# A change to a kernel

A Trainium2 kernel in raw Bass. Each change is traced through the code before it is run; then its result is given, and at the end why.

## The inputs

From the reference program:

~~~python
kernel_name = 'mk_lm_tower_d4_tok_ids768_r4_a88902'
~~~

The reference program's inputs, by name, type and shape:

~~~text
x: int32 [16, 128]
L0_tok_token_emb_table: float32 [119547, 192]
L0_tok_token_type_emb_table: float32 [2, 192]
L0_tok_full_position_emb_table: float32 [128, 192]
L0_attn_Wq: float32 [192, 192]
L0_attn_bq: float32 [192]
L0_attn_Wk: float32 [192, 192]
L0_attn_bk: float32 [192]
L0_attn_Wv: float32 [192, 192]
L0_attn_bv: float32 [192]
L0_ffn_router_w: float32 [16, 192]
L0_ffn_w1: float32 [192, 3072]
L0_ffn_w2: float32 [3072, 192]
L1_attn_norm_w: float32 [192]
L1_attn_norm_b: float32 [192]
L1_attn_in_w: float32 [768, 192]
L1_attn_conv_w: float32 [384, 4]
L1_attn_conv_b: float32 [384]
L1_attn_xproj_w: float32 [44, 384]
L1_attn_dt_w: float32 [384, 12]
L1_attn_dt_b: float32 [384]
L1_attn_A_log: float32 [384, 16]
L1_attn_D: float32 [384]
L1_attn_out_w: float32 [192, 384]
L1_ffn_Wr: float32 [8, 192]
L1_ffn_W1: float32 [8, 768, 192]
L1_ffn_b1: float32 [8, 768]
L1_ffn_W2: float32 [8, 192, 768]
L1_ffn_b2: float32 [8, 192]
L1_ffn_sW1: float32 [768, 192]
L1_ffn_sb1: float32 [768]
L1_ffn_sW2: float32 [192, 768]
L1_ffn_sb2: float32 [192]
L2_attn_w_qkv: float32 [576, 192]
L2_attn_b_qkv: float32 [576]
L2_attn_w_proj: float32 [192, 192]
L2_attn_b_proj: float32 [192]
L2_ffn_P: float32 [8, 192, 16]
L2_ffn_C: float32 [8, 64, 16]
L2_ffn_W1: float32 [8, 64, 16, 32]
L2_ffn_b1: float32 [8, 64, 32]
L2_ffn_W2: float32 [8, 64, 32, 16]
L2_ffn_b2: float32 [8, 64, 16]
L2_ffn_G1: float32 [128, 64]
L2_ffn_g1b: float32 [64]
L2_ffn_G2: float32 [64, 192]
L2_ffn_g2b: float32 [192]
L3_attn_w_qkv: float32 [192, 2304]
L3_attn_scale: float32 [12]
L3_attn_w_out: float32 [768, 192]
L3_attn_b_out: float32 [192]
L3_ffn_switch_w: float32 [192, 8]
L3_ffn_switch_b: float32 [8]
L3_ffn_w1: float32 [8, 192, 768]
L3_ffn_b1: float32 [8, 768]
L3_ffn_w2: float32 [8, 768, 192]
L3_ffn_b2: float32 [8, 192]
~~~

## The kernel

This version passes the check below. Parts that the changes do not touch are left out, as marked.

~~~python
from contextlib import ExitStack
import concourse.bass as bass
from concourse import mybir
# ... lines 4 to 9 stand in the diff
ACT = mybir.ActivationFunctionType
AX = mybir.AxisListType
P = 128
NB = 16
D = 192
DC = 96
NG = 4
GS = NB // NG
GT = GS * P
T = NB * P
LN_EPS = 1e-5
BIG = 3.0e38
RND = 1.5 * 2.0 ** 23
LN2_HI, LN2_LO = 0.693359375, -2.12194440e-4
class Chain:
    def __init__(self, eng, sem):
        self.eng, self.sem, self.base, self.n = eng, sem, 0, 0
    def round(self, i, per_round, before=0):
        assert self.n == before
        self.base, self.n = before + i * per_round, 0
        self.per_round = per_round
    def end_round(self, before=0):
        assert self.n == self.per_round, self.n
        self.n = before
    def after(self, rounds):
        self.base, self.n = rounds * self.per_round, 0
    def step(self, ins):
        self.n += 1
        ins.then_inc(self.sem, 1)
        self.eng.wait_ge(self.sem, self.base + self.n)
class Stage:
    def __init__(self, nc, name):
        self.nc, self.name, self.ctx, self.sems = nc, name, ExitStack(), []
    def __enter__(self):
        self.ctx.__enter__()
        return self
    def __exit__(self, *a):
        self.ctx.__exit__(*a)
# ... lines 48 to 50 left out
    def sb(self, name, shape, dt=F32):
        return self.ctx.enter_context(self.nc.sbuf_tensor(f"{self.name}_{name}", shape, dt))
    def psum(self, name, shape, dt=F32):
        return self.ctx.enter_context(self.nc.psum_tensor(f"{self.name}_{name}", shape, dt))
    def sem(self, name):
        self.sems.append(self.nc.alloc_semaphore(f"{self.name}_{name}"))
        return self.sems[-1]
    def block(self):
        return self.ctx.enter_context(self.nc.Block())
def along(ap, axis, shape):
    return ap.unsqueeze(axis).to_broadcast(shape)
def embed_stage(nc, m, a):
    with Stage(nc, "emb") as s:
        ids = s.sb("ids", [P, NB], I32)
# ... lines 65 to 84 left out
        def _(pool):
            pool.wait_ge(ids_in, 16)
            for b in range(NB):
                nc.gpsimd.indirect_dma_start(
                    m.h[:, b, :], None, a["table"],
                    bass.IndirectOffsetOnAxis(ap=ids[:, b:b + 1], axis=0)).then_inc(rows_in, 16)
# ... lines 91 to 96 left out
        def _(v):
# ... lines 98 to 100 left out
            nc.vector.tensor_scalar(sep[:], ids_f[:], 102.0, None, ALU.is_equal).then_inc(sep_ready, 1)
            v.wait_ge(seg_ready, 1)
            for t in range(2):
                c.step(nc.vector.tensor_scalar(seg_is[:, t, :], counts[:, 0:NB], float(t), None, ALU.is_equal))
            v.wait_ge(rows_in, 16 * NB)
            v.wait_ge(consts_in, 80)
            c.step(nc.vector.tensor_tensor(m.h[:], m.h[:], along(pos[:], 1, [P, NB, D]), ALU.add))
# ... lines 108 to 119 left out
def exp_steps(nc, c, x, n, p, bits):
# ... lines 121 to 130 left out
def norm_stage(nc, m, a, name, src=None, router=None, n_routes=0, affine=None, want_xn=False, add_src=False):
    src = m.h if src is None else src
    with Stage(nc, name) as s:
# ... lines 134 to 145 left out
        if affine is not None:
            gain = s.sb("gain", [P, D])
            shift = s.sb("shift", [P, D])
# ... lines 149 to 159 left out
        def _(sp):
            if router is not None:
                sp.dma_start(wr[:], a[router]).then_inc(w_in, 16)
            if affine is not None:
                sp.dma_start(gain[:], a[affine[0]]).then_inc(w_in, 16)
                sp.dma_start(shift[:], a[affine[1]]).then_inc(w_in, 16)
# ... lines 166 to 228 left out
        def _(act):
            act.wait_ge(var_ready, 1)
            nc.scalar.activation(std[:], var[:], ACT.Sqrt).then_inc(std_ready, 1)
            with act.Fori(0, NG // 2) as i:
                for k in range(2):
# ... lines 234 to 237 left out
                    nc.scalar.activation(cols[k][:], turned[k][0:DC], ACT.Copy).then_inc(cols_ready[k], 1)
                if router is not None:
                    for k in range(2):
                        g = 2 * i + k
                        act.wait_ge(cols_routed[k], i + 1)
                        nc.scalar.activation(
                            m.logits[:, bass.ds(g * GS, GS), 0:n_routes],
                            route_ps[k][:, 0:GS * n_routes].rearrange("p (t e) -> p t e", e=n_routes),
                            ACT.Copy).then_inc(logits_kept[k], 1)
        @block.gpsimd
        def _(pool):
            with pool.Fori(0, NG // 2) as i:
                for k in range(2):
                    g = 2 * i + k
                    if want_xn:
                        pool.wait_ge(rows_ready[k], i + 1)
                        nc.gpsimd.tensor_copy(m.xn[:, bass.ds(g * GS, GS), :], rows[k][:]).then_inc(rows_kept[k], 1)
                    pool.wait_ge(cols_ready[k], i + 1)
                    nc.gpsimd.tensor_copy(m.xt[:, :, bass.ds(g * GT, GT)], cols[k][:]).then_inc(cols_kept[k], 1)
# ... lines 257 to 264 left out
def gate_stage(nc, m, a, name, E, top, tie, soft_first, bias=None, keep_probs=False, keep_rank=False):
    with Stage(nc, name) as s:
# ... lines 267 to 271 left out
        whole, part, bits = s.sb("whole", [P, NB, E]), s.sb("part", [P, NB, E]), s.sb("bits", [P, NB, E], I32)
        work = s.sb("work", [P, 2, NB, E, E])
        tie_sb = s.sb("tie", [P, E, E])
        bias_sb = s.sb("bias", [P, E])
# ... lines 276 to 279 left out
        def _(sp):
            sp.dma_start(tie_sb[:], a[tie]).then_inc(tie_in, 16)
            if bias:
                sp.dma_start(bias_sb[:], a[bias]).then_inc(tie_in, 16)
# ... lines 284 to 312 left out
def experts_stage(nc, m, a, name, tiles, func, w1, w2):
    E, NT = len(tiles), sum(tiles)
    NUP = 3
    assert NT % NUP == 0
    with Stage(nc, name) as s:
# ... lines 318 to 324 left out
        cleared = s.sem("cleared")
# ... lines 326 to 329 left out
        def _(sp):
# ... lines 331 to 333 left out
            sp.dma_start(place, fresh).then_inc(cleared, 16)
            sp.wait_ge(cleared, 16)
        @block.gpsimd
        def _(pool):
            with pool.Fori(0, NG) as g:
                pool.wait_ge(up_ready, g * NT)
                nc.gpsimd.tensor_copy(xg[:], m.xt[:, :, bass.ds(g * GT, GT)]).then_inc(xg_ready, 1)
# ... lines 341 to 367 left out
        def _(act):
            act.wait_ge(w_in, 32)
            act.sem_inc(h_ready, NUP)
# ... lines 371 to 395 left out
def grouped_stage(nc, m, a):
    with Stage(nc, "gr") as s:
# ... lines 398 to 443 left out
        back = [s.sem(f"back{b}") for b in range(NB)]
# ... lines 445 to 448 left out
        def _(sp):
# ... lines 450 to 466 left out
            for b in range(NB):
                sp.dma_start(brought[:, b], o_rows[b]).then_inc(back[b], 16)
        @block.gpsimd
        def _(pool):
# ... lines 471 to 475 left out
            for x in xs:
                nc.gpsimd.memset(x[DC:KX], 1.0).then_inc(cleared, 1)
            pool.wait_ge(cleared, 2)
# ... lines 479 to 490 left out
            for i in range(NT3):
# ... lines 492 to 496 left out
                nc.gpsimd.tensor_copy(w1c[i % 2].rearrange("k c f p -> k (c f p)"),
                                      w1[:, bass.ds(e, 1), :].rearrange("k a c -> k (a c)")).then_inc(w1_ready, 1)
# ... lines 499 to 503 left out
                nc.gpsimd.tensor_copy(w2c[i % 2][:].rearrange("p f d -> p (f d)"),
                                      w2[:, bass.ds(e, 1), :].rearrange("p a c -> p (a c)")).then_inc(w2_ready, 1)
# ... lines 506 to 508 left out
        def _(pe):
# ... lines 510 to 529 left out
            def turn(i):
# ... lines 531 to 557 left out
            pe.wait_ge(split, 1)
            flat = [x[:].rearrange("p e t -> p (e t)") for x in (picked_bf, ahead)]
# ... lines 560 to 585 left out
        def _(act):
# ... lines 587 to 597 left out
            for i in range(NT3):
                if i >= 2:
                    act.wait_ge(dn_ready, i - 1)
                for half, (f0, f1) in enumerate(((0, 4), (4, F3))):
                    act.wait_ge(up_ready, 2 * i + half + 1)
                    nc.scalar.activation(ht[i % 2][:, f0:f1, :].rearrange("p f t -> p (f t)"),
                                         up[i % 2 * 2 + half][:, 0:(f1 - f0) * P], ACT.Relu).then_inc(h_ready, 1)
# ... lines 605 to 607 left out
        def _(v):
# ... lines 609 to 611 left out
            def flat(x):
                return x.rearrange("p e t -> p (e t)")
# ... lines 614 to 622 left out
            v.sem_inc(split, 1)
# ... lines 624 to 632 left out
            for k in range(2):
# ... lines 634 to 637 left out
                v.sem_inc(placed, 1)
# ... lines 639 to 642 left out
            v.sem_inc(tiles_known, 1)
# ... lines 644 to 666 left out
            v.wait_ge(cleared, 2)
# ... lines 668 to 676 left out
            for b in range(NB):
                v.wait_ge(back[b], 16)
# ... lines 679 to 683 left out
H0, HD0 = 12, 16
HG, HJ = 3, 4
def retention_stage(nc, m, a, scratch):
    with Stage(nc, "ret") as s:
# ... lines 688 to 705 left out
        back = s.sb("back", [P, NB, D])
        q_ps, k_ps, kv_ps = (s.psum(n, [P, 512]) for n in ("q_ps", "k_ps", "kv_ps"))
        sc = s.psum("sc", [P, HJ, 512])
        o_ps = s.psum("o_ps", [P, 512])
        w_in, xs_ready, proj_ready = s.sem("w_in"), s.sem("xs_ready"), s.sem("proj_ready")
        qkv_ready, sc_ready, ret_ready = s.sem("qkv_ready"), s.sem("sc_ready"), s.sem("ret_ready")
# ... lines 712 to 717 left out
        def _(sp):
# ... lines 719 to 721 left out
            with sp.Fori(0, NB) as b:
                sp.wait_ge(normed, b + 1)
                sp.dma_start(scratch[bass.ds(b, 1)].rearrange("b h s d -> s (b h) d"), o[:]).then_inc(stored, 16)
# ... lines 725 to 728 left out
        def _(pool):
            with pool.Fori(0, NB) as b:
                pool.wait_ge(proj_ready, b)
                nc.gpsimd.tensor_copy(xs[:], m.xt[:, :, bass.ds(b * P, P)]).then_inc(xs_ready, 1)
        @block.tensor
        def _(pe):
# ... lines 735 to 747 left out
            def scores(b):
                pe.wait_ge(qkv_ready, b + 1)
                pe.wait_ge(ret_ready, b)
                for g in range(HG):
                    for j in range(HJ):
                        at = slice(32 * j, 32 * j + HD0)
                        last = nc.tensor.matmul(sc[:, j, g * P:(g + 1) * P], k[at, g, :], q[at, g, :],
                                                start=True, stop=True)
                last.then_inc(sc_ready, 1)
# ... lines 757 to 789 left out
        def _(v):
            c = Chain(v, dve)
            v.wait_ge(w_in, 16 * 8)
            def biased(b, par):
# ... lines 794 to 797 left out
                nc.vector.tensor_tensor(kv[par][:], kv_ps[:, 0:2 * D], bkv[:], ALU.add).then_inc(qkv_ready, 1)
            def sequence(b, par, more=True):
                c.round(b, 9)
                v.wait_ge(sc_ready, b + 1)
# ... lines 802 to 811 left out
                heads = [P, H0, HD0]
                c.step(nc.vector.tensor_tensor(o[:], o_ps[:, 0:D].rearrange("p (h d) -> p h d", d=HD0),
                                               kv[par][:, 0:D].rearrange("p (h d) -> p h d", d=HD0), ALU.add))
                nc.vector.tensor_reduce(rs[:], o[:], AX.X, ALU.add).then_inc(rs_ready, 1)
# ... lines 816 to 818 left out
                nc.vector.tensor_reduce(rsq[:], sq[:], AX.X, ALU.add).then_inc(rsq_ready, 1)
# ... lines 820 to 824 left out
                nc.vector.tensor_tensor(o[:], o[:], along(rs[:], 2, heads), ALU.mult).then_inc(normed, 1)
# ... lines 826 to 839 left out
def switch_stage(nc, m, a):
    with Stage(nc, "sw") as s:
# ... lines 842 to 916 left out
        def _(pe):
# ... lines 918 to 927 left out
            def turn(e):
# ... lines 929 to 967 left out
        def _(act):
            act.wait_ge(turned, 1)
            nc.scalar.activation(p_col[:], col_ps[0:NB, 0:P], ACT.Copy).then_inc(copied, 1)
# ... lines 971 to 980 left out
        def _(v):
            c = Chain(v, dve)
            full, flat = [P, NB, E7], [P, NB, D]
# ... lines 984 to 1040 left out
HT = SM // ET
# ... lines 1042 to 1048 left out
NBLK = SM // EB
# ... lines 1050 to 1053 left out
        self.eng, self.sem, self.n = eng, sem, 0
# ... lines 1055 to 1060 left out
    def step(self, ins):
        self.need(self.mark(ins))
# ... lines 1063 to 1078 left out
def codes_stage(nc, m, a):
    with Stage(nc, "cod") as s:
# ... lines 1081 to 1144 left out
        def _(pe):
# ... lines 1146 to 1198 left out
            def unit(g, k, j):
# ... lines 1200 to 1207 left out
                half, code = f // NBLK, f % NBLK
                nc.tensor.matmul(gate[u % BANKS][:], sel_g[:, code, :], wt[g % 2][:, 2 * sub + half, :],
                                 start=True, stop=True).then_inc(gate_ready, 1)
            def down(step):
                g, k = step // STEPS, step % STEPS
                half = k // HT
# ... lines 1214 to 1244 left out
            for g in range(NG):
                for k in range(STEPS):
# ... lines 1247 to 1251 left out
                    if g + 1 < NG:
                        turn = prep_turn(g + 1)
# ... lines 1254 to 1276 left out
        def _(act):
# ... lines 1278 to 1306 left out
            def keep_comb(n):
# ... lines 1308 to 1310 left out
                nc.scalar.activation(comb_t[:, n % 2, :], comb[:], ACT.Copy).then_inc(comb_kept, 1)
            def unit(g, k, j):
# ... lines 1313 to 1317 left out
                nc.scalar.activation(hp[step % HOLD][:, j, :], up[u % BANKS][:], ACT.Gelu_apprx_tanh,
                                     bias=b1[:, sub * HT + f:sub * HT + f + 1]).then_inc(h_ready, 1)
# ... lines 1320 to 1346 left out
            for g in range(NG):
                for k in range(STEPS):
# ... lines 1349 to 1355 left out
                    if g + 1 < NG:
                        turn = prep_turn(g + 1)
                        if 5 <= k < 7:
                            keep(turn + Z_AT + k - 5, z_half(k - 5), misc[:])
                        if k == 7:
                            act.wait_ge(misc_kept, turn + Z_AT + 2)
# ... lines 1362 to 1381 left out
        def _(v):
            own = Own(v, dve)
            full = [P, SS, SM]
            maxed, cleared, found, chosen, inverted = ([0] * GS for _ in range(5))
            def rest_z(g):
# ... lines 1387 to 1389 left out
                nc.vector.tensor_tensor(z_rest, z, z_part[0][:], ALU.subtract).then_inc(z_rest_ready, 1)
            def low_z(g):
                v.wait_ge(z_mid, g + 1)
                nc.vector.tensor_tensor(z_part[2][:], z_rest, z_part[1][:], ALU.subtract).then_inc(z_low, 1)
# ... lines 1394 to 1397 left out
            def shift(g, t):
# ... lines 1399 to 1401 left out
                nc.vector.tensor_tensor(ex[:, cols, :], lg[:, cols, :], along(best[:, cols, 0], 2, full),
                                        ALU.subtract).then_inc(shifted, 1)
# ... lines 1404 to 1409 left out
            def weights(g, t):
                own.need(found[t])
                v.wait_ge(exped, g + 1)
                cols = tile_cols(t)
                chosen[t] = own.mark(nc.vector.scalar_tensor_tensor(ex[:, cols, :], lg[:, cols, :], -0.99 * BIG,
                                                                    ex[:, cols, :], ALU.is_lt, ALU.mult))
# ... lines 1416 to 1425 left out
            def rest_w(g, t):
                v.wait_ge(w_high, GS * g + t + 1)
                nc.vector.tensor_tensor(by_block(t), by_block(t), part_of(0, t), ALU.subtract).then_inc(w_rest, 1)
            def low_w(g, t):
                v.wait_ge(w_mid, GS * g + t + 1)
                nc.vector.tensor_tensor(part_of(2, t), by_block(t), part_of(1, t), ALU.subtract).then_inc(w_low, 1)
# ... lines 1432 to 1446 left out
            nc.vector.tensor_tensor(w1_part[2], w1, w1_part[1], ALU.subtract).then_inc(w1_split, 1)
# ... lines 1448 to 1469 left out
            nc.vector.tensor_tensor(b2_part[2][:], b2, b2_part[1][:], ALU.subtract).then_inc(b2_ready, 1)
# ... lines 1471 to 1531 left out
def mamba_stage(nc, m, a):
    NIT = ROUNDS_M * DS
    with Stage(nc, "mam") as s:
# ... lines 1535 to 1759 left out
        def _(act):
            def keep_pre(c, bank, ready, kept, n):
                act.wait_ge(ready, n + 1)
                nc.scalar.activation(u_pre[:, c, :, PAD:PAD + P], by_seq(bank), ACT.Copy).then_inc(kept, 1)
            def keep_u(r, c, bank, ready, kept, n):
                act.wait_ge(ready, n + 1)
                nc.scalar.activation(u[r % 2][:, c, :], bank, ACT.Silu, bias=conv_b[:, c:c + 1]).then_inc(kept, 1)
            def keep_dbl(r, bank, ready, kept, n):
                act.wait_ge(ready, n + 1)
                nc.scalar.activation(dbl[:], bank, ACT.Copy).then_inc(dbl_kept, 1)
                nc.scalar.activation(c_part[r % 2][:], bank[0:CP, :], ACT.Copy).then_inc(kept, 1)
            def keep_dt(r, c, bank, ready, kept, n):
                act.wait_ge(ready, n + 1)
                nc.scalar.activation(delta[r % 2][:, c, :], bank, ACT.Relu, bias=dt_b[:, c:c + 1])
                nc.scalar.activation(soft[:, c, :], bank, ACT.Abs, bias=dt_b[:, c:c + 1]).then_inc(kept, 1)
            def mid_c(r):
# ... lines 1776 to 1779 left out
                nc.scalar.activation(c_part[r % 2][rows, :], c_rest[rows, :], ACT.Copy).then_inc(c_mid_ready, 1)
            def exp_of_soft(r):
                nc.scalar.activation(soft, soft, ACT.Exp, scale=-1.0).then_inc(exp_soft, 1)
            def log_of_soft(r):
                act.wait_ge(exp_soft, r + 1)
                nc.scalar.activation(soft, soft, ACT.Ln, bias=1.0).then_inc(soft_ready, 1)
# ... lines 1786 to 1788 left out
            def decays(it, c):
# ... lines 1790 to 1792 left out
                if n == 0:
                    act.wait_ge(cleared, MC * r + c + 1)
                    act.wait_ge(delta_ready, r + 1)
                nc.scalar.activation(live(da[:, c, :], r % 2), live(delta[r % 2][:, c, :], r % 2), ACT.Exp,
                                     scale=decay[:, c, n:n + 1]).then_inc(exp_ready, 1)
# ... lines 1798 to 1840 left out
        def _(v):
# ... lines 1842 to 1853 left out
            def weight(it):
# ... lines 1855 to 1857 left out
                nc.vector.tensor_tensor(x[:], x[:], along(c_ps[:], 1, [P, MC, MT]), ALU.mult).then_inc(weighted, 1)
# ... lines 1859 to 1870 left out
            for c in range(MC):
                clear(c, 0).then_inc(cleared, 1)
            for r in range(ROUNDS_M):
                for n in range(DS):
# ... lines 1875 to 1877 left out
                    if n == DS - 1 and r + 1 < ROUNDS_M:
                        v.wait_ge(scanned, MC * (it + 1))
                        for c in range(MC):
                            clear(c, 1 - r % 2).then_inc(cleared, 1)
# ... lines 1882 to 1894 left out
HP = H3 // 2
# ... lines 1896 to 1900 left out
def attention_stage(nc, m, a):
    BH = 3
    with Stage(nc, "att") as s:
# ... lines 1904 to 1908 left out
        scale = s.sb("scale", [P, HP])
# ... lines 1910 to 1916 left out
        down = [s.sb(f"down{i}", [P, H3]) for i in range(2)]
# ... lines 1918 to 1935 left out
        heads = [P, H3, P]
# ... lines 1937 to 1942 left out
        def _(pool):
            def logits(b):
# ... lines 1945 to 1948 left out
                nc.gpsimd.tensor_tensor(x, along(se[b % NRING][:], 1, heads), cut, ALU.subtract).then_inc(summed, 1)
# ... lines 1950 to 1959 left out
        def _(pe):
            def scores(b):
                at = slice(b * P, (b + 1) * P)
                if b >= 2:
                    pe.wait_ge(pt_copied, b - 2)
                    pe.wait_ge(ot_copied, b - 2)
                pe.wait_ge(dots_ready, b)
                for n, w in enumerate((wq, wk)):
                    for i in range(HP):
                        for c in range(2):
                            last = nc.tensor.matmul(wide[:, 2 * n + i // BH, (i % BH) * P:(i % BH + 1) * P],
                                                    w[:, c, i * P:(i + 1) * P], m.xt[:, c, at],
                                                    start=(c == 0), stop=(c == 1))
                last.then_inc(q_ready, 1)
                pe.wait_ge(v_copied, b)
                for n in range(2):
                    for c in range(2):
                        last = nc.tensor.matmul(narrow[:, n, 0:BH * P], m.xt[:, c, at],
                                                wv[:, c, n * BH * P:(n + 1) * BH * P], start=(c == 0), stop=(c == 1))
                last.then_inc(v_ready, 1)
                pe.wait_ge(qk_copied, b + 1)
                for n in range(4):
                    nc.tensor.matmul(wide[:, n, 0:BH * P], m.ident[:], diag[:].rearrange("p i t -> p (i t)"),
                                     start=True, stop=False)
                for i in range(HP):
                    for j in range(2):
                        rows = slice(HD3 * j, HD3 * (j + 1))
                        nc.tensor.matmul(wide[:, 2 * j + i // BH, (i % BH) * P:(i % BH + 1) * P],
                                         q[rows, i, :], k_sb[rows, i, :], start=False, stop=(i % BH == BH - 1))
                for i in range(HP):
                    last = nc.tensor.matmul(se_ps[:, 0:P], q[:, i, :], k_sb[:, i, :], start=(i == 0), stop=(i == HP - 1))
                last.then_inc(sc_ready, 1)
# ... lines 1992 to 2021 left out
        def _(act):
            def front(b):
                act.wait_ge(q_ready, b + 1)
                for i in range(HP):
                    nc.scalar.activation(q[:, i, :], wide[:, i // BH, (i % BH) * P:(i % BH + 1) * P], ACT.Copy,
                                         scale=scale[:, i:i + 1])
                nc.scalar.activation(k_sb[:].rearrange("p (n i) t -> p n (i t)", n=2), wide[:, 2:4, 0:BH * P],
                                     ACT.Copy).then_inc(qk_copied, 1)
                act.wait_ge(v_ready, b + 1)
                nc.scalar.activation(val[b % NRING][:].rearrange("p (n t) -> p n t", n=2), narrow[:, :, 0:BH * P],
                                     ACT.Copy).then_inc(v_copied, 1)
                act.wait_ge(sc_ready, b + 1)
                if b >= NRING:
                    act.wait_ge(lifted, b - NRING + 1)
                nc.scalar.activation(se[b % NRING][:], se_ps[:, 0:P], ACT.Copy, scale=-1.0 / H3)
                nc.scalar.activation(neg[b % NRING][:].rearrange("p (n i) t -> p n (i t)", n=4), wide[:, :, 0:BH * P],
                                     ACT.Copy).then_inc(dots_ready, 1)
            def softmax(b):
                x = probs[b % 2]
                act.wait_ge(lifted, b + 1)
                for n in range(H3):
                    last = nc.scalar.activation(x[:, n, :], x[:, n, :], ACT.Exp, bias=down[b % 2][:, n:n + 1],
                                                accum_out=total[b % 2][:, n:n + 1])
                last.then_inc(exped, 1)
                act.wait_ge(parted, b + 1)
                for n in range(H3):
                    last = nc.scalar.activation(x[:, n, :], x[:, n, :], ACT.Copy, scale=part[b % 2][:, n:n + 1])
                last.then_inc(probs_ready, 1)
            def back(b):
                act.wait_ge(pt_ready, b + 1)
                nc.scalar.activation(pt[:].rearrange("p (n i) t -> p n (i t)", n=4), wide[:, :, 0:BH * P], ACT.Copy)\
                    .then_inc(pt_copied, 1)
                act.wait_ge(ot_ready, b + 1)
                nc.scalar.activation(ot[:].rearrange("p (n i) t -> p n (i t)", n=2), narrow[:, :, 0:BH * P],
                                     ACT.Copy).then_inc(ot_copied, 1)
                act.wait_ge(out_ready, b + 1)
                act.wait_ge(out_added, b)
                nc.scalar.activation(out_row[:], out_ps[:, 0:D], ACT.Copy).then_inc(out_kept, 1)
# ... lines 2060 to 2069 left out
        def _(v):
# ... lines 2071 to 2081 left out
            nc.vector.tensor_scalar(scale[:], scale[:], -1.0, None, ALU.mult).then_inc(turned_sign, 1)
            nc.vector.tensor_tensor(m.h[:], m.h[:], along(bo[:], 1, [P, NB, D]), ALU.add).then_inc(bo_added, 1)
            for b in range(NB):
# ... lines 2085 to 2088 left out
                for r in range(ROUNDS):
                    v.sem_inc(apart, 1)
# ... lines 2091 to 2095 left out
                    v.sem_inc(apart, 1)
# ... lines 2097 to 2110 left out
QEPS, QMAX = 1.1920929e-07, 127.0
# ... lines 2112 to 2129 left out
def quant_weights_stage(nc, m, a, z):
    with Stage(nc, "qw") as s:
# ... lines 2132 to 2143 left out
        w_in, x_maxed, x_shared, w_ready, wt_ready, dg_ready, row_ready, dve, wt_kept, row_kept = (
            s.sem(n) for n in ("w_in x_maxed x_shared w_ready wt_ready dg_ready row_ready dve wt_kept row_kept").split())
# ... lines 2146 to 2151 left out
        def _(pool):
            pool.wait_ge(x_maxed, 1)
            nc.gpsimd.partition_all_reduce(x_all[:], x_max[:], P, bass.bass_isa.ReduceOp.max).then_inc(x_shared, 1)
# ... lines 2155 to 2168 left out
        def _(act):
            act.wait_ge(wt_ready, 1)
            for c in range(2):
                last = nc.scalar.activation(z.wt[:, c, :], wt_ps[c][0:DC, :], ACT.Copy)
            last.then_inc(wt_kept, 1)
            act.wait_ge(row_ready, 1)
            nc.scalar.activation(z.w_row[:].rearrange("p (n t) -> p n t", n=2), row_ps[:, :, 0:4 * DC], ACT.Copy)\
                .then_inc(row_kept, 1)
        @block.vector
        def _(v):
            c = Chain(v, dve)
            nc.vector.tensor_reduce(x_max[:], m.xn[:], AX.XY, ALU.max, apply_absolute_value=True).then_inc(x_maxed, 1)
            v.wait_ge(w_in, 32)
            c.step(nc.vector.tensor_reduce(w_max[:], w[:], AX.X, ALU.max, apply_absolute_value=True))
            scale_steps(nc, c, w_scale[:], w_inv[:], w_max[:])
            full = [DC, WC, D]
            c.step(nc.vector.tensor_tensor(w[:], w[:], along(w_inv[:], 2, full), ALU.mult))
            quant_steps(nc, c, w_int[:], w[:], None, work[:])
            v.sem_inc(w_ready, 1)
# ... lines 2188 to 2197 left out
            c.step(nc.vector.tensor_scalar(z.bias_row[:], b_row[:], RND, -RND, ALU.add, ALU.add))
def quant_qkv_stage(nc, m, a, z):
    N = NQ8 // 2
    with Stage(nc, "qq") as s:
# ... lines 2202 to 2209 left out
        maxed, shared, dve, dve2 = (s.sem(n) for n in "maxed shared dve dve2".split())
        taken = [s.sem(f"taken{i}") for i in range(2)]
# ... lines 2212 to 2217 left out
        def _(pool):
            with pool.Fori(0, NB // 2) as i:
                for k in range(2):
                    pool.wait_ge(turned[k], i)
                    nc.gpsimd.tensor_copy(x_tile[k][:], z.x_int[:, bass.ds(2 * i + k, 1), :]
                                          .rearrange("p a d -> p (a d)")).then_inc(taken[k], 1)
            pool.wait_ge(maxed, 1)
            nc.gpsimd.partition_all_reduce(all_max2[:], all_max[:], P, bass.bass_isa.ReduceOp.max).then_inc(shared, 1)
        @block.tensor
        def _(pe):
            with pe.Fori(0, NB // 2) as i:
                for k in range(2):
                    pe.wait_ge(taken[k], i + 1)
# ... lines 2231 to 2244 left out
        def _(act):
            with act.Fori(0, NB // 2) as i:
                for k in range(2):
                    act.wait_ge(turned[k], i + 1)
                    act.wait_ge(acc_ready[k], i)
                    nc.scalar.activation(xt[k][:].rearrange("p c t -> p (c t)"), t_ps[k][0:DC, 0:2 * P], ACT.Copy)\
                        .then_inc(copied[k], 1)
        @block.vector
        def _(v):
            c = Chain(v, dve)
            with v.Fori(0, NB // 2) as i:
                c.round(i, 4)
                for k in range(2):
                    t = 2 * i + k
                    v.wait_ge(acc_ready[k], i + 1)
                    row = z.qkv[:, bass.ds(t, 1), :].rearrange("p a n -> p (a n)")
                    c.step(nc.vector.tensor_tensor(row.rearrange("p (a n) -> p a n", a=2), acc[k][:, :, 0:N],
                                                   z.bias_row[:].rearrange("p (a n) -> p a n", a=2), ALU.add))
                    v.sem_inc(summed[k], 1)
                    c.step(nc.vector.tensor_tensor(real[k][:], row, z.acc_row[:], ALU.mult))
                    nc.vector.tensor_reduce(tile_max[:, bass.ds(t, 1)], real[k][:], AX.X, ALU.max,
                                            apply_absolute_value=True).then_inc(dve2, 1)
                c.end_round()
            v.wait_ge(dve2, NB)
            c.after(NB // 2)
            nc.vector.tensor_reduce(all_max[:], tile_max[:], AX.X, ALU.max).then_inc(maxed, 1)
            v.wait_ge(shared, 1)
            scale_steps(nc, c, z.s_qkv[:], inv[:], all_max2[:])
            c.step(nc.vector.tensor_scalar(z.requant_row[:], z.acc_row[:], inv[:, 0:1], None, ALU.mult))
            c.step(nc.vector.tensor_tensor(z.x0[:], z.s_qkv[:], z.s_qkv[:], ALU.mult))
            c.step(nc.vector.tensor_scalar(z.x0[:], z.x0[:], HD0 ** -0.5, None, ALU.mult))
            c.step(nc.vector.reciprocal(z.neg_x0[:], z.x0[:]))
            c.step(nc.vector.tensor_scalar(z.x0[:], z.neg_x0[:], RND, -RND, ALU.add, ALU.add))
            c.step(nc.vector.tensor_tensor(inv[:], z.x0[:], z.neg_x0[:], ALU.is_lt))
            c.step(nc.vector.tensor_tensor(z.neg_x0[:], z.x0[:], inv[:], ALU.add))
            c.step(nc.vector.tensor_scalar(z.x0[:], z.neg_x0[:], -1.0, None, ALU.mult))
            c.step(nc.vector.tensor_scalar(z.x0_15[:], z.x0[:], 15.0, None, ALU.mult))
# ... lines 2282 to 2311 stand in the diff
        @block.tensor
        def _(pe):
            def scores(b):
                pe.wait_ge(taken, b + 1)
                pe.wait_ge(qkt_copied, b)
                for n in range(2):
                    for g in range(HG):
                        at = (n * HG + g) * P
                        last = nc.tensor.transpose(t_ps[:, at:at + P], qk8[:, n, g].rearrange("p j d -> p (j d)"),
                                                   m.bf_ident[:])
                last.then_inc(qkt_ready, 1)
                pe.wait_ge(qkt_copied, b + 1)
                pe.wait_ge(x_ready, b)
                for g in range(HG):
                    for j in range(HJ):
                        rows = slice(32 * j, 32 * j + HD0)
# ... lines 2328 to 2334 stand in the diff
                    last = nc.tensor.transpose(smt_ps[:, n // 6, (n % 6) * P:(n % 6 + 1) * P], sm[:, n, :],
                                               m.bf_ident[:])
                last.then_inc(smt_ready, 1)
                pe.wait_ge(smt_copied, b + 1)
                pe.wait_ge(ctx_kept, b)
                for g in range(HG):
# ... lines 2341 to 2423 stand in the diff
                c.step(nc.vector.tensor_scalar(cand[:], fac[:], RND, -RND, ALU.add, ALU.add))
# ... lines 2425 to 2445 stand in the diff
        work = s.sb("work", [P, NB, D])
        b_row = s.sb("b_row", [P, D])
        out_row, inv_row, b_int = (s.sb(n, [P, D]) for n in ("out_row", "inv_row", "b_int"))
        c_max, c_all, s_ctx, inv_ctx, ns, s_pre = (s.sb(n, [P, 1]) for n in
                                                   ("c_max", "c_all", "s_ctx", "inv_ctx", "ns", "s_pre"))
        c_tile = [s.sb(f"c_tile{i}", [P, D], BF16) for i in range(2)]
        ct = [s.sb(f"ct{i}", [DC, 2, P], BF16) for i in range(2)]
        part = [s.sb(f"part{i}", [P, D]) for i in range(2)]
        t_ps = [s.psum(f"t_ps{i}", [P, 1024], BF16) for i in range(2)]
        acc = [s.psum(f"acc{i}", [P, 512]) for i in range(2)]
        w_in, maxed, shared, c8_ready, dve = (s.sem(n) for n in "w_in maxed shared c8_ready dve".split())
        taken = [s.sem(f"taken{i}") for i in range(2)]
        turned = [s.sem(f"turned{i}") for i in range(2)]
        copied = [s.sem(f"copied{i}") for i in range(2)]
        acc_ready = [s.sem(f"acc_ready{i}") for i in range(2)]
        summed = [s.sem(f"summed{i}") for i in range(2)]
        block = s.block()
        @block.sync
        def _(sp):
            sp.dma_start(b_row[:], a["Q_bp"]).then_inc(w_in, 16)
        @block.gpsimd
        def _(pool):
            pool.wait_ge(maxed, 1)
            nc.gpsimd.partition_all_reduce(c_all[:], c_max[:], P, bass.bass_isa.ReduceOp.max).then_inc(shared, 1)
            pool.wait_ge(c8_ready, 1)
            with pool.Fori(0, NB // 2) as i:
                for k in range(2):
                    pool.wait_ge(turned[k], i)
                    nc.gpsimd.tensor_copy(c_tile[k][:], c8[:, bass.ds(2 * i + k, 1), :]
                                          .rearrange("p a d -> p (a d)")).then_inc(taken[k], 1)
        @block.tensor
        def _(pe):
            with pe.Fori(0, NB // 2) as i:
                for k in range(2):
                    pe.wait_ge(taken[k], i + 1)
# ... lines 2481 to 2493 left out
        def _(act):
            with act.Fori(0, NB // 2) as i:
                for k in range(2):
                    act.wait_ge(turned[k], i + 1)
                    act.wait_ge(acc_ready[k], i)
                    nc.scalar.activation(ct[k][:].rearrange("p c t -> p (c t)"), t_ps[k][0:DC, 0:2 * P], ACT.Copy)\
                        .then_inc(copied[k], 1)
        @block.vector
        def _(v):
            c = Chain(v, dve)
            c.step(nc.vector.tensor_reduce(c_max[:], z.ctx[:], AX.XY, ALU.max, apply_absolute_value=True))
# ... lines 2505 to 2509 left out
            quant_steps(nc, c, c8[:], z.ctx[:], ns[:, 0:1], work[:])
            v.sem_inc(c8_ready, 1)
# ... lines 2512 to 2515 left out
            c.step(nc.vector.tensor_scalar(b_int[:], b_row[:], RND, -RND, ALU.add, ALU.add))
            done = c.n
            with v.Fori(0, NB // 2) as i:
                for k in range(2):
# ... lines 2520 to 2523 left out
                    v.sem_inc(summed[k], 1)
                    nc.vector.tensor_tensor(part[k][:], part[k][:], out_row[:], ALU.mult).then_inc(dve, 1)
                    v.wait_ge(dve, at + 2)
                    row = m.h[:, bass.ds(2 * i + k, 1), :].rearrange("p a d -> p (a d)")
                    nc.vector.tensor_tensor(row, row, part[k][:], ALU.add)
def s_l2attn(nc, m, a):
    norm_stage(nc, m, a, "n4", want_xn=True)
    with Stage(nc, "quant") as s:
# ... lines 2532 to 2535 left out
        z.acc_row, z.bias_row, z.requant_row = (s.sb(n, [P, NQ8]) for n in ("acc_row", "bias_row", "requant_row"))
        z.qkv = s.sb("qkv", [P, NB, NQ8])
        z.ctx = s.sb("ctx", [P, NB, D])
        z.s_qkv, z.x0, z.neg_x0, z.x0_15, z.half, z.inv_x0 = (
            s.sb(n, [P, 1]) for n in ("s_qkv", "x0", "neg_x0", "x0_15", "half", "inv_x0"))
# ... lines 2541 to 2544 left out
def consts():
    import numpy as np
    i = np.arange(P)
    c = {
# ... lines 2549 to 2552 left out
        "mean_w": np.full((P, P), 1.0 / (P * HD0), np.float32),
# ... lines 2554 to 2588 left out
def layout(x):
# ... lines 2590 to 2594 left out
    def heads(w):
# ... lines 2596 to 2610 left out
    def halves(w):
        return w.T.reshape(2, DC, -1).transpose(1, 0, 2)
# ... lines 2613 to 2741 left out
~~~

## The check

Each version is built for the chip and then run in the instruction-level simulator with its race detector on. The run must end, and the outputs must be finite and agree with the reference within bounds. A version can fail by a data race, a semaphore race, a deadlock, NaN or inf, wrong values, a read of memory that it has not written, or a refusal by the build. The simulator fills memory that was never written with NaN and refuses most reads of bytes that still belong to an earlier tile. The race detector takes semaphore waits and drains, with what follows from them, as order. Queue order serves between TensorE's matmuls and transposes, except in the row-tile case below; on another engine it does not order a compute instruction's write after an earlier compute instruction's read, whatever the distance. It also counts as data races, when nothing orders them, two engines on one PSUM bank and 32-partition quadrant, reads included; two matmuls from different row tiles of one tiling mode into one bank and quadrant; and two Pool instructions in which different Q7 cores both read or both write the same 16 partitions, the cores being counted from each operand's start partition. A wait on an engine's compute instruction covers its earlier compute instructions. Most reads of SBUF or PSUM bytes last written under another tensor's name are refused, padding included.

## Change 1, to the kernel above

~~~diff
--- before.py
+++ after.py
@@ -4,6 +4,7 @@
 F32 = mybir.dt.float32
 BF16 = mybir.dt.bfloat16
 I32 = mybir.dt.int32
+U32 = mybir.dt.uint32
 I16 = mybir.dt.int16
 BF16_ONE = 0x3F80
 ALU = mybir.AluOpType
@@ -2282,30 +2283,39 @@
             c.step(nc.vector.tensor_scalar(z.half[:], z.neg_x0[:], 0.5, None, ALU.mult))
             c.step(nc.vector.reciprocal(z.inv_x0[:], z.x0[:]))
             c.step(nc.vector.tensor_scalar(z.inv_x0[:], z.inv_x0[:], 1.0 - 2.0 ** -22, None, ALU.mult))
+TOP_EXP = float(2 ** 15) * (1.0 - 2.0 ** -21)
 def quant_heads_stage(nc, m, a, z):
     NH, W = H0, HG * P
     with Stage(nc, "qh") as s:
         scaled = s.sb("scaled", [P, NQ8])
         qk8 = s.sb("qk8", [P, 2, HG, HJ, 2 * HD0], BF16)
-        v8 = [s.sb(f"v8{i}", [P, D], BF16) for i in range(2)]
+        v8 = [s.sb(f"v8{i}", [P, D], BF16) for i in range(4)]
         qkt = s.sb("qkt", [P, 2, HG, P], BF16)
-        x = s.sb("x", [P, NH, P])
-        h1 = s.sb("h1", [P, NH, P])
-        h2 = s.sb("h2", [P, NH, P])
-        bits = s.sb("bits", [P, NH, P], I32)
+        x = [s.sb(f"x{i}", [P, NH, P]) for i in range(2)]
+        low2, low16 = s.sb("low2", [P, NH, P]), s.sb("low16", [P, NH, P])
+        quot, turn = s.sb("quot", [P, NH, P]), s.sb("turn", [P, NH, P])
+        power = s.sb("power", [P, NH, P], I32)
+        whole = s.sb("whole", [P, NH, P], U32)
         sm = s.sb("sm", [P, NH, P], BF16)
         smt = s.sb("smt", [P, NH, P], BF16)
+        down = [s.sb(f"down{i}", [P, NH]) for i in range(2)]
         mx, esum, fac, cand, ok = (s.sb(n, [P, NH]) for n in ("mx", "esum", "fac", "cand", "ok"))
+        shift = s.sb("shift", [P, 1])
         t_ps = s.psum("t_ps", [P, 1024], BF16)
         sc = s.psum("sc", [P, HJ, 512])
         smt_ps = s.psum("smt_ps", [P, 2, 1024], BF16)
         ctx_ps = s.psum("ctx_ps", [P, 512])
-        names = ("cleared taken qkt_ready qkt_copied sc_ready x_ready sm_ready smt_ready smt_copied "
-                 "ctx_ready ctx_kept dve").split()
-        (cleared, taken, qkt_ready, qkt_copied, sc_ready, x_ready, sm_ready, smt_ready, smt_copied,
-         ctx_ready, ctx_kept, dve) = (s.sem(n) for n in names)
+        names = ("cleared taken qkt_ready qkt_copied sc_ready max_ready x_ready clipped scaled_ready "
+                 "rest_ready halved floored sm_ready smt_ready smt_copied ctx_ready ctx_kept dve").split()
+        (cleared, taken, qkt_ready, qkt_copied, sc_ready, max_ready, x_ready, clipped, scaled_ready,
+         rest_ready, halved, floored, sm_ready, smt_ready, smt_copied, ctx_ready, ctx_kept, dve) = (
+             s.sem(n) for n in names)
         block = s.block()
         heads = [P, NH, P]
+        def flat(t):
+            return t[:].rearrange("p n t -> p (n t)")
+        def by_bank(t):
+            return t.rearrange("p (j g) t -> p j g t", j=HJ)
         @block.gpsimd
         def _(pool):
             nc.gpsimd.memset(qk8[:], 0.0).then_inc(cleared, 1)
@@ -2328,7 +2338,7 @@
                         last = nc.tensor.matmul(sc[:, j, g * P:(g + 1) * P], qkt[rows, 0, g, :], qkt[rows, 1, g, :],
                                                 start=True, stop=True)
                 last.then_inc(sc_ready, 1)
-            def contexts(b, par):
+            def contexts(b):
                 pe.wait_ge(sm_ready, b + 1)
                 pe.wait_ge(smt_copied, b)
                 for n in range(NH):
@@ -2341,83 +2351,108 @@
                     for j in range(HJ):
                         h = HJ * g + j
                         last = nc.tensor.matmul(ctx_ps[:, h * HD0:(h + 1) * HD0], smt[:, j * HG + g, :],
-                                                v8[par][:, h * HD0:(h + 1) * HD0], start=True, stop=True)
+                                                v8[b % 4][:, h * HD0:(h + 1) * HD0], start=True, stop=True)
                 last.then_inc(ctx_ready, 1)
-            scores(0)
-            with pe.Fori(0, NB // 2 - 1) as i:
-                for par in range(2):
-                    scores(2 * i + par + 1)
-                    contexts(2 * i + par, par)
-            scores(NB - 1)
-            contexts(NB - 2, 0)
-            contexts(NB - 1, 1)
+            for b in range(2):
+                scores(b)
+            for b in range(NB):
+                if b + 2 < NB:
+                    scores(b + 2)
+                contexts(b)
         @block.scalar
         def _(act):
-            def front(b):
+            def turn_qk(b):
                 act.wait_ge(qkt_ready, b + 1)
                 act.wait_ge(sc_ready, b)
                 nc.scalar.activation(qkt[:].rearrange("p n g t -> p (n g t)"), t_ps[:, 0:2 * W], ACT.Copy)\
                     .then_inc(qkt_copied, 1)
+            def lower(b):
+                act.wait_ge(max_ready, b + 1)
+                if b >= 2:
+                    act.wait_ge(floored, b - 1)
+                for n in range(NH):
+                    j, g = n // HG, n % HG
+                    last = nc.scalar.activation(x[b % 2][:, n, :], sc[:, j, g * P:(g + 1) * P], ACT.Identity,
+                                                bias=down[b % 2][:, n:n + 1])
+                last.then_inc(x_ready, 1)
+            def quotients(b):
+                act.wait_ge(clipped, b + 1)
+                nc.scalar.activation(flat(quot), flat(x[b % 2]), ACT.Identity, bias=shift[:, 0:1],
+                                     scale=z.inv_x0[:, 0:1]).then_inc(scaled_ready, 1)
+            def halves(b):
+                act.wait_ge(rest_ready, b + 1)
+                nc.scalar.activation(flat(x[b % 2]), flat(x[b % 2]), ACT.Identity, bias=z.neg_x0[:, 0:1], scale=0.5)\
+                    .then_inc(halved, 1)
+            def weights(b):
+                act.wait_ge(floored, b + 1)
+                act.wait_ge(smt_ready, b)
+                nc.scalar.activation(flat(sm), flat(whole), ACT.Copy).then_inc(sm_ready, 1)
             def back(b):
                 act.wait_ge(smt_ready, b + 1)
                 act.wait_ge(ctx_ready, b)
                 nc.scalar.activation(smt[:].rearrange("p (n k) t -> p n (k t)", n=2), smt_ps[:, :, 0:6 * P], ACT.Copy)\
                     .then_inc(smt_copied, 1)
                 act.wait_ge(ctx_ready, b + 1)
-                nc.scalar.activation(z.ctx[:, bass.ds(b, 1), :].rearrange("p a d -> p (a d)"), ctx_ps[:, 0:D],
-                                     ACT.Copy).then_inc(ctx_kept, 1)
-            front(0)
-            with act.Fori(0, NB - 1) as b:
-                front(b + 1)
-                back(b)
+                nc.scalar.activation(z.ctx[:, b, :], ctx_ps[:, 0:D], ACT.Copy).then_inc(ctx_kept, 1)
+            turn_qk(0)
+            lower(0)
+            turn_qk(1)
+            for b in range(NB):
+                quotients(b)
+                if b + 1 < NB:
+                    lower(b + 1)
+                halves(b)
+                if b + 2 < NB:
+                    turn_qk(b + 2)
+                if b:
+                    back(b - 1)
+                weights(b)
             back(NB - 1)
         @block.vector
         def _(v):
             c = Chain(v, dve)
-            v.wait_ge(cleared, 1)
-            def to_8_bits(b, par, first=False):
-                row = z.qkv[:, bass.ds(b, 1), :].rearrange("p a n -> p (a n)")
-                c.step(nc.vector.tensor_tensor(scaled[:], row, z.requant_row[:], ALU.mult))
+            def to_8_bits(b):
+                c.step(nc.vector.tensor_tensor(scaled[:], z.qkv[:, b, :], z.requant_row[:], ALU.mult))
                 c.step(nc.vector.tensor_scalar(scaled[:], scaled[:], RND, RND + QMAX, ALU.add, ALU.min))
-                if not first:
+                if b:
                     v.wait_ge(qkt_ready, b)
-                    v.wait_ge(ctx_ready, b - 1)
+                if b >= 4:
+                    v.wait_ge(ctx_ready, b - 3)
                 for n in range(2):
                     nc.vector.tensor_scalar(
                         qk8[:, n, :, :, 0:HD0],
                         scaled[:, n * D:(n + 1) * D].rearrange("p (g j d) -> p g j d", g=HG, j=HJ),
                         RND - QMAX - 1.0, -RND, ALU.max, ALU.add)
-                nc.vector.tensor_scalar(v8[par][:], scaled[:, 2 * D:3 * D], RND - QMAX - 1.0, -RND, ALU.max, ALU.add)\
+                nc.vector.tensor_scalar(v8[b % 4][:], scaled[:, 2 * D:3 * D], RND - QMAX - 1.0, -RND, ALU.max, ALU.add)\
                     .then_inc(taken, 1)
-            def softmax(b, par, more=True):
-                c.round(b, 27, before=2)
+                v.wait_ge(taken, b + 1)
+            def maxima(b):
                 v.wait_ge(sc_ready, b + 1)
                 scores = sc[:, :, 0:W].rearrange("p j (g t) -> p j g t", t=P)
-                def by_bank(t):
-                    return t.rearrange("p (j g) t -> p j g t", j=HJ)
                 c.step(nc.vector.tensor_reduce(mx[:].rearrange("p (j g) -> p j g", j=HJ), scores, AX.X, ALU.max))
-                c.step(nc.vector.tensor_tensor(
-                    by_bank(x[:]), scores,
-                    mx[:].rearrange("p (j g) -> p j g", j=HJ).unsqueeze(3).to_broadcast([P, HJ, HG, P]),
-                    ALU.subtract))
-                v.sem_inc(x_ready, 1)
-                if more:
-                    to_8_bits(b + 1, 1 - par)
-                fx, f1, f2, fb = (t[:].rearrange("p n t -> p (n t)") for t in (x, h1, h2, bits))
-                nc.vector.tensor_scalar(f2, fx, -7.5, 16.0 * RND, ALU.add, ALU.add)
-                c.step(nc.vector.tensor_scalar(f1, fx, -0.5, 2.0 * RND, ALU.add, ALU.add))
-                c.step(nc.vector.scalar_tensor_tensor(f1, f1, 0.5, fx, ALU.mult, ALU.add))
-                c.step(nc.vector.scalar_tensor_tensor(fx, f2, -1.0 / 16, f1, ALU.mult, ALU.add))
-                c.step(nc.vector.tensor_scalar(fx, fx, z.x0_15[:, 0:1], None, ALU.max))
-                c.step(nc.vector.tensor_scalar(f1, fx, z.half[:, 0:1], z.inv_x0[:, 0:1], ALU.add, ALU.mult))
-                c.step(nc.vector.tensor_scalar(f1, f1, RND, -RND, ALU.add, ALU.add))
-                c.step(nc.vector.scalar_tensor_tensor(fx, f1, z.neg_x0[:, 0:1], fx, ALU.mult, ALU.add))
-                nc.vector.tensor_scalar(fb, f1, -float(1 << 23), float((127 + 15) << 23), ALU.mult, ALU.add)
-                c.step(nc.vector.tensor_scalar(fx, fx, 0.5, z.neg_x0[:, 0:1], ALU.mult, ALU.add))
-                c.step(nc.vector.tensor_scalar(f1, f1, 0.0, -(2.0 ** -21), ALU.is_equal, ALU.mult))
-                c.step(nc.vector.scalar_tensor_tensor(fx, f1, 1.0, fx, ALU.add, ALU.mult))
-                c.step(nc.vector.tensor_tensor(fx, fx, fb.bitcast(F32), ALU.mult))
-                c.step(nc.vector.tensor_reduce(esum[:], x[:], AX.X, ALU.add))
+                nc.vector.tensor_scalar(down[b % 2][:], mx[:], -1.0, None, ALU.mult).then_inc(max_ready, 1)
+                v.wait_ge(max_ready, b + 1)
+            def clip(b):
+                v.wait_ge(x_ready, b + 1)
+                fx = flat(x[b % 2])
+                c.step(nc.vector.tensor_scalar(flat(low16), fx, -7.5, 16.0 * RND, ALU.add, ALU.add))
+                c.step(nc.vector.tensor_scalar(flat(low2), fx, -0.5, 2.0 * RND, ALU.add, ALU.add))
+                c.step(nc.vector.scalar_tensor_tensor(flat(turn), flat(low2), 0.5, fx, ALU.mult, ALU.add))
+                c.step(nc.vector.scalar_tensor_tensor(fx, flat(low16), -1.0 / 16, flat(turn), ALU.mult, ALU.add))
+                nc.vector.tensor_scalar(fx, fx, z.x0_15[:, 0:1], None, ALU.max).then_inc(clipped, 1)
+            def rest(b):
+                v.wait_ge(scaled_ready, b + 1)
+                fx = flat(x[b % 2])
+                c.step(nc.vector.tensor_scalar(flat(quot), flat(quot), RND, -RND, ALU.add, ALU.add))
+                nc.vector.scalar_tensor_tensor(fx, flat(quot), z.neg_x0[:, 0:1], fx, ALU.mult, ALU.add)\
+                    .then_inc(rest_ready, 1)
+                c.step(nc.vector.tensor_scalar(flat(power), flat(quot), -float(1 << 23), float((127 + 15) << 23),
+                                               ALU.mult, ALU.add))
+            def floors(b):
+                v.wait_ge(halved, b + 1)
+                fx = flat(x[b % 2])
+                c.step(nc.vector.scalar_tensor_tensor(fx, flat(power).bitcast(F32), TOP_EXP, fx, ALU.min, ALU.mult))
+                c.step(nc.vector.tensor_reduce(esum[:], x[b % 2][:], AX.X, ALU.add))
                 c.step(nc.vector.tensor_scalar(esum[:], esum[:], 2.0 ** 31, None, ALU.min))
                 c.step(nc.vector.reciprocal(fac[:], esum[:]))
                 c.step(nc.vector.tensor_scalar(fac[:], fac[:], 2.0 ** 31, None, ALU.mult))
@@ -2425,21 +2460,25 @@
                 c.step(nc.vector.tensor_tensor(ok[:], cand[:], esum[:], ALU.mult))
                 c.step(nc.vector.tensor_scalar(ok[:], ok[:], 2.0 ** 31, -1.0, ALU.is_gt, ALU.mult))
                 c.step(nc.vector.tensor_tensor(fac[:], cand[:], ok[:], ALU.add))
-                c.step(nc.vector.tensor_tensor(x[:], x[:], along(fac[:], 2, heads), ALU.mult))
-                c.step(nc.vector.tensor_scalar(f1, fx, 2.0 ** -24, RND, ALU.mult, ALU.add))
-                c.step(nc.vector.tensor_scalar(f1, f1, -RND, None, ALU.add))
-                c.step(nc.vector.scalar_tensor_tensor(f2, fx, 2.0 ** -24, f1, ALU.mult, ALU.is_lt))
-                v.wait_ge(smt_ready, b)
-                nc.vector.tensor_tensor(sm[:].rearrange("p n t -> p (n t)"), f1, f2, ALU.subtract)\
-                    .then_inc(sm_ready, 1)
-                if more:
-                    c.end_round(before=2)
-            to_8_bits(0, 0, first=True)
-            with v.Fori(0, NB // 2 - 1) as i:
-                for par in range(2):
-                    softmax(2 * i + par, par)
-            softmax(NB - 2, 0)
-            softmax(NB - 1, 1, more=False)
+                if b:
+                    v.wait_ge(sm_ready, b)
+                c.step(nc.vector.tensor_tensor(whole[:], x[b % 2][:], along(fac[:], 2, heads), ALU.mult))
+                nc.vector.tensor_scalar(flat(whole), flat(whole), 24, None, ALU.logical_shift_right)\
+                    .then_inc(floored, 1)
+                v.wait_ge(floored, b + 1)
+            v.wait_ge(cleared, 1)
+            c.step(nc.vector.tensor_tensor(shift[:], z.half[:], z.inv_x0[:], ALU.mult))
+            for b in range(2):
+                to_8_bits(b)
+            maxima(0)
+            for b in range(NB):
+                clip(b)
+                if b + 1 < NB:
+                    maxima(b + 1)
+                rest(b)
+                if b + 2 < NB:
+                    to_8_bits(b + 2)
+                floors(b)
 def quant_out_stage(nc, m, a, z):
     with Stage(nc, "qo") as s:
         c8 = s.sb("c8", [P, NB, D], BF16)
~~~

### Trace

1. The hunks in order.
   - `U32` is added.
   - `TOP_EXP` is added.
   - `v8` grows from 2 to 4 buffers. `x` becomes two buffers. `h1, h2, bits` become `low2, low16, quot, turn, power, whole`. `down[2]` and `shift` are new.
   - The semaphores `max_ready, clipped, scaled_ready, rest_ready, halved, floored` are new.
   - PE: loops are unrolled, `scores` runs two blocks ahead, and `contexts` uses `v8[b % 4]`.
   - ACT: adds `lower`, `quotients`, `halves`, `weights`.
   - DVE: split into `to_8_bits, maxima, clip, rest, floors`, with a final uint32 shift by 24.

2. Space. One `[P, 12, 128]` fp32 tile is 6144 B per partition.
   - Before: x, h1, h2, bits = 24,576 B. After: x twice, low2, low16, quot, turn, power, whole = 8 tiles = 49,152 B. `v8` adds 768 B. Growth is about 25 KB.
   - Held by `z`: NQ8 = 576, so qkv is 16*576*4 = 36,864 B, ctx is 12,288 B and three rows are 6,912 B. Held by `m`: h 12,288 B, xt 2*2048*4 = 16,384 B, xn 12,288 B, plus other members in left-out lines.
   - The stage itself: 49,152 + scaled 2,304 + qk8 2,048 + v8 1,536 + qkt 2,048 + sm and smt 6,144 = about 63 KB.
   - The visible total is near 160 KB against about 208 KiB, so the build is not shown to run out.
   - PSUM is unchanged: t_ps 1 bank, sc 4, smt_ps 2, ctx_ps 1, which makes 8.

3. PE order against its waits. The order is scores(0), scores(1), then scores(2), contexts(0), and so on.
   - scores(b) waits `taken >= b+1`, `qkt_copied >= b`, then `qkt_copied >= b+1` and `x_ready >= b`.
   - scores(1): its matmuls overwrite sc after `x_ready >= 1`, which is lower(0) on ACT. lower(0) waits `max_ready >= 1`, so DVE's reduce of sc in maxima(0) is finished too.

4. Deadlock trial, first trips.
   - DVE: to_8_bits(0) gives taken=1. to_8_bits(1) waits `qkt_ready >= 1`, set by PE scores(0). taken=2. maxima(0) waits sc_ready 1.
   - ACT: turn_qk(0) then lower(0) needs max_ready 1, which arrives. turn_qk(1) waits qkt_ready 2 (PE scores(1) transposes, after taken 2 and qkt_copied 1) and sc_ready 1.
   - PE: scores(1) ends with sc_ready 2, then scores(2) waits taken 3.
   - DVE: clip(0) gives clipped 1. maxima(1) waits sc_ready 2, max_ready 2. ACT quotients(0), then lower(1) gives x_ready 2.
   - DVE: rest(0), then to_8_bits(2) waits qkt_ready 2, taken 3. PE transposes for 2 give qkt_ready 3 and then wait qkt_copied 3. ACT halves(0) then turn_qk(2) waits sc_ready 2. PE proceeds with x_ready 2.
   - DVE: floors(0) waits halved 1, floored 1. ACT weights(0) gives sm_ready 1. PE contexts(0) transposes, smt_ready 1, and waits smt_copied 1.
   - ACT at b=1: quotients(1) needs clipped 2. DVE clip(1) needs x_ready 2, met. lower(2) needs max_ready 3, where maxima(2) needs sc_ready 3, met since scores(2) precedes contexts(0). It also needs floored >= 1, met. halves(1), turn_qk(3) needs qkt_ready 4: PE scores(3) comes after contexts(0), which waits smt_copied 1. That is ACT's back(0), and back(0) sits after turn_qk(3) in ACT's b=1 trip.

5. Does that close a cycle? ACT's b=1 trip is quotients(1), lower(2), halves(1), turn_qk(3), back(0), weights(1).
   - turn_qk(3) waits `qkt_ready >= 4`.
   - The fourth `qkt_ready` is PE's scores(3) transposes.
   - PE's loop: at b=0 scores(2), contexts(0); at b=1 scores(3), contexts(1).
   - contexts(0) executes `pe.wait_ge(smt_copied, b + 1)`, that is smt_copied >= 1, after its transposes.
   - `smt_copied` is incremented only in `back`, and back(0) stands behind turn_qk(3) in ACT's queue: `if b + 2 < NB: turn_qk(b + 2)` precedes `if b: back(b - 1)`.
   - So PE waits for smt_copied 1, ACT waits for qkt_ready 4, and each holds the other's producer.

6. Check of the index arithmetic. ACT's trip b=0 issues turn_qk(2), needing qkt_ready 3, and no back. Trip b=1 issues turn_qk(3), needing qkt_ready 4. qkt_ready is raised once per scores call, by `last.then_inc(qkt_ready, 1)` after the transpose loops. Counts: scores(0)=1, scores(1)=2, scores(2)=3, scores(3)=4. Before scores(3) stand scores(2) and contexts(0). contexts contains no smt_copied source. DVE produces neither semaphore, so no third party breaks the circle. The wait is on the engine queue, and the waits block everything behind them on ACT and PE.

7. Other accesses, briefly.
   - `x[b % 2]` reuse: lower(b) waits floored b-1, which covers floors(b-2). Closed.
   - `quot`: quotients(1) on ACT overwrites what the DVE power step of block 0 reads. It waits clipped 2, and clip(1) follows rest(0)'s awaited step. Closed.
   - `whole`: DVE's rewrite waits `sm_ready >= b`, which is weights(b-1). Closed.
   - `v8[b % 4]`: to_8_bits(b) waits ctx_ready b-3, which is contexts(b-4). Closed.
   - `down[b % 2]`: maxima(b+1) rewrites what lower(b-1) read. clip(b) before it waits x_ready b+1. Closed.
   - `sm`: weights waits smt_ready b. Closed.
   - PSUM: lower(b) reads sc after max_ready and PE writes it after x_ready. Closed.

8. The `Chain` counts. No `round` is used in this DVE block, so base stays 0 and n climbs per step. The non-chain increments go to other semaphores. No race is seen there.

9. Arithmetic. The uint32 output of an fp32 multiply, rounded to an integer and then shifted, is a possible value question when the conversion rounds. The Trainium skill does not say how that cast rounds. It would matter only if the run ended.

10. Ranking. The circle of step 5 does not depend on timing: PE stops in contexts(0) and ACT in turn_qk(3) on every schedule. DVE then reaches clip(2), whose x_ready 3 is already given by lower(2). It passes that, and in maxima(3) waits for sc_ready 4, which never comes. The forecast is a hang in the second trip, before any output comparison.

Verdict before the run: it deadlocks (chance of passing: 3 in 100).

### Result

The version deadlocked.

~~~text
DeadlockException: Deadlock detected!
simulate(): machine quiescent with 7 timeline(s) still parked — deadlock:
  Core 0: PE waits for ACT, ACT waits for PE.
  The program has branches, so an instruction said to be still to come may never run.
  Core 0: PE is stuck at I-11359 (EventSemaphore, just before kernel.py:2353): qh_smt_copied (Sem114) is 0 and must be >= 1. ACT I-12145 (Activation, kernel.py:2393) would add 1, but comes 3 instructions after I-12141, where ACT is stuck; 15 more instructions would add to it.
  Core 0: ACT is stuck at I-12141 (EventSemaphore, just before kernel.py:2367): qh_qkt_ready (Sem102) is 3 and must be >= 4. PE I-11379 (Matmult, kernel.py:2330) would add 1, but comes 19 instructions after I-11359, where PE is stuck; 12 more instructions would add to it.
  Core 0: DVE is stuck at I-12687 (TensorReduce, kernel.py:2432): qh_sc_ready (Sem104) is 3 and must be >= 4. PE I-11393 (Matmult, kernel.py:2338) would add 1, but comes 32 instructions after I-11359, where PE is stuck; 12 more instructions would add to it.
  Core 0: PL is stuck at I-13434 (EventSemaphore, just before kernel.py:50): barrier_Pool_Activation_PE_DVE_SP_gather (Sem96) is 1 and must be >= 4. SP I-13444 (Drain, just before kernel.py:2504) would add 1, but comes 1 instruction after I-13432, where SP is stuck; 78 more instructions would add to it.
  ... the rest is left out
~~~

## Trying a fix

Step 5 found this circle: PE at kernel.py:2353 holds `qh_smt_copied` at 0 of 1, while ACT's `turn_qk(3)` sees `qh_qkt_ready` 3 of 4. ACT must run `back(b - 1)` before `turn_qk(b + 2)`, PE's own order, which keeps the two-block lead.

~~~diff
--- before.py
+++ after.py
@@ -2403,8 +2403,8 @@
                     lower(b + 1)
                 halves(b)
+                if b:
+                    back(b - 1)
                 if b + 2 < NB:
                     turn_qk(b + 2)
-                if b:
-                    back(b - 1)
                 weights(b)
             back(NB - 1)
~~~

`back(b - 1)` needs only `scores(b + 1)` and `contexts(b - 1)`, fed by ACT's previous trip through `turn_qk(b + 1)`, `lower(b)` and `weights(b - 1)`. It then releases PE for `scores(b + 2)`. No count or space changes, and the buffer guards still hold. The remaining risk is values never compared so far: the fused quotient and the uint32 cast. Products of 2^24 or more are already integers, so the cast should not move the shifted result. Chance of passing: 88 in 100.

The patched version passed the check.

The run confirms that the hang is gone and that the outputs agree with the reference. It shows nothing of a chip, where the patched version was not run. The patch cures the fault and keeps the two-block lead. `turn_qk(b + 2)` now also stands behind the context copy in `back(b - 1)`, with its wait on `ctx_ready`. That wait adds no new dependence on PE, whose queue has the matmuls of `contexts(b - 1)` ahead of the transposes of `scores(b + 2)` that `turn_qk(b + 2)` waits for.

## Why change 1 failed

The deciding rule is in the code and the message: a wait blocks all later instructions of its engine. In the earlier passing kernel, `scores` led `contexts` by one block and ACT ran `front(b + 1)` then `back(b)`, so the two queues agreed. A chip would hang too, since the Trainium skill's page "Debugging Trainium Hangs" lists unsatisfiable semaphore waits as a cause (not run).

The trace in hindsight. The forecast was right, and by the real cause. Steps 4 and 5 decided it, and step 10 also foresaw where DVE stops.

Step 2 is false at "qk8 2,048" and at "qkt 2,048": each tile holds 768 bf16 elements per partition, 1,536 B. With both mended, the terms that step 2 lists for the stage add to 62,208 B. The totals for `z` and `m` rest partly on left-out lines (`NQ8`, `m.xt`, `m.xn`); the version was built, so space is settled.

Step 9's doubt about the fp32 to uint32 cast is settled for the simulator by the patched version, which keeps those lines; the chip's cast was not run. The deadlock report says nothing on step 7's reuse checks; the patched version keeps those accesses and raised no race there.

To carry over. When one engine's work is moved a block further ahead, write out the queues of the engines that wait on each other for the first two or three trips. Check that no wait of one engine stands ahead of an increment that another engine needs before it can reach the instruction that would satisfy that wait, directly or through a third engine.
